# Hand-scheduled tail for the last two batches of the two-layer LoRA/MoE kernel, with a small reorder of the layer-0 factor products and a shorter warm-up

A Trainium2 kernel in raw Bass, reviewed for correctness before it was run.

## The reference

~~~python
import numpy as np
import jax
import jax.numpy as jnp
def _softmax(x, axis=-1):
    return jax.nn.softmax(x, axis=axis)
def _gelu(x):
    return jax.nn.gelu(x, approximate=True)
def _silu(x):
    return jax.nn.silu(x)
def _sigmoid(x):
    return jax.nn.sigmoid(x)
def _layernorm(x, axis=-1, eps=1e-05):
    m = jnp.mean(x, axis=axis, keepdims=True)
    v = jnp.var(x, axis=axis, keepdims=True)
    return (x - m) / jnp.sqrt(v + eps)
def _scatter_add(tgt, idx, src, axis=0):
    return tgt.at[idx].add(src)
def _segment_sum(src, seg, n):
    return jax.ops.segment_sum(src, seg, n)
kernel_name = 'mk_adaln_ffn_d2_seqx_r8_81d26d'
def setup_inputs(seed: int=0):
    np.random.seed(seed)
    _w = jnp.asarray
    def _rec_inputs():
        import jax
        import jax.numpy as jnp
        _rk = jax.random.key(seed)
        x = -0.000125 + 0.9999 * jax.random.normal(jax.random.fold_in(_rk, 1), (8, 128, 512), jnp.float32)
        _lenS = 128 - jax.random.randint(jax.random.fold_in(_rk, 7), (8,), 0, max(1, 128 // 4) + 1, jnp.int32)
        _lenS2 = 128 - jax.random.randint(jax.random.fold_in(_rk, 8), (8,), 0, max(1, 128 // 4) + 1, jnp.int32)
        itok_B_0_23 = jax.random.randint(jax.random.fold_in(_rk, 11), (8,), 0, 24, jnp.int32)
        itok_B_0_15 = jax.random.randint(jax.random.fold_in(_rk, 12), (8,), 0, 16, jnp.int32)
        return (x, itok_B_0_23, itok_B_0_15)
    x, itok_B_0_23, itok_B_0_15 = _rec_inputs()
    def _L0_cond_setup():
        import jax, jax.numpy as jnp
        import numpy as np
        R = 16
        ALPHA = 32
        SCALING = ALPHA / R
        SLOTS = 32
        IN_F = 512
        OUT_F = 512
        B, T = (8, 128)
        key = jax.random.key(seed)
        k1, k2, k3, k4, k5, k6 = jax.random.split(key, 6)
        x = jax.random.normal(k1, (B, T, IN_F), dtype=jnp.float32)
        adapter_mapping = jax.random.randint(k2, (B,), 0, SLOTS, dtype=jnp.int32)
        W = jax.random.normal(k3, (OUT_F, IN_F), dtype=jnp.float32) * 0.02
        b = jax.random.normal(k4, (OUT_F,), dtype=jnp.float32) * 0.02
        lora_As = jax.random.normal(k5, (SLOTS, IN_F, R), dtype=jnp.float32) * 0.02
        lora_Bs = jax.random.normal(k6, (SLOTS, R, OUT_F), dtype=jnp.float32) * 0.02
        return {'x': x, 'adapter_mapping': adapter_mapping, 'W': W, 'b': b, 'lora_As': lora_As, 'lora_Bs': lora_Bs}
    _L0_cond_all = _L0_cond_setup()
    _L0_cond_in = {k: v for k, v in _L0_cond_all.items() if k in ('W', 'b', 'lora_As', 'lora_Bs')}
    del _L0_cond_all
    def _L0_ffn_setup():
        import jax, jax.numpy as jnp
        import numpy as np
        LORA_R = 16
        SCALE = 16.0 / np.sqrt(16.0)
        NUM_EXPERTS = 4
        TOP_K = 2
        IN_F = 512
        OUT_F = 512
        key = jax.random.key(seed)
        k_x, k_a, k_b, k_r = jax.random.split(key, 4)
        x = jax.random.normal(k_x, (2, 256, IN_F), dtype=jnp.float32)
        A = jax.random.normal(k_a, (NUM_EXPERTS, LORA_R, IN_F), dtype=jnp.float32) * (1.0 / np.sqrt(IN_F))
        B = jax.random.normal(k_b, (NUM_EXPERTS, OUT_F, LORA_R), dtype=jnp.float32) * 0.02
        Wr = jax.random.normal(k_r, (NUM_EXPERTS, IN_F), dtype=jnp.float32) * 0.02
        return {'x': x, 'A': A, 'B': B, 'Wr': Wr}
    _L0_ffn_all = _L0_ffn_setup()
    _L0_ffn_in = {k: v for k, v in _L0_ffn_all.items() if k in ('A', 'B', 'Wr')}
    del _L0_ffn_all
    def _L1_cond_setup():
        import jax, jax.numpy as jnp
        import numpy as np
        MAX_LORAS = 16
        IN, OUT = (512, 512)
        B, S = (8, 256)
        key = jax.random.key(seed)
        k1, k2, k3 = jax.random.split(key, 3)
        x = jax.random.normal(k1, (B, S, IN), dtype=jnp.float32)
        adapter_ids = jax.random.randint(k2, (B,), 0, MAX_LORAS)
        weight = jax.random.normal(k3, (MAX_LORAS, OUT, IN), dtype=jnp.float32) * 0.02
        return {'x': x, 'adapter_ids': adapter_ids, 'weight': weight}
    _L1_cond_all = _L1_cond_setup()
    _L1_cond_in = {k: v for k, v in _L1_cond_all.items() if k in ('weight',)}
    del _L1_cond_all
    def _L1_ffn_setup():
        import jax, jax.numpy as jnp
        import numpy as np
        BATCH, TOK, DIM, OUT = (4, 256, 512, 512)
        E, R, TOP_K = (8, 16, 2)
        SCALING = 16.0 / R
        key = jax.random.key(seed)
        ks = jax.random.split(key, 6)
        return {'x': jax.random.normal(ks[0], (BATCH, TOK, DIM), dtype=jnp.float32), 'W_base': jax.random.normal(ks[1], (OUT, DIM), dtype=jnp.float32) / np.sqrt(DIM), 'b_base': jax.random.normal(ks[2], (OUT,), dtype=jnp.float32) * 0.01, 'W_gate': jax.random.normal(ks[3], (E, DIM), dtype=jnp.float32) * 0.01, 'A': jax.random.normal(ks[4], (E, R, DIM), dtype=jnp.float32) / np.sqrt(DIM), 'B': jax.random.normal(ks[5], (OUT, OUT // OUT * R * 0 + R), dtype=jnp.float32)[None].repeat(E, 0) * 0.0 + jax.random.normal(ks[5], (E, OUT, R), dtype=jnp.float32) * 0.02}
    _L1_ffn_all = _L1_ffn_setup()
    _L1_ffn_in = {k: v for k, v in _L1_ffn_all.items() if k in ('W_base', 'b_base', 'W_gate', 'A', 'B')}
    del _L1_ffn_all
    return {'x': x, 'itok_B_0_23': itok_B_0_23, 'itok_B_0_15': itok_B_0_15, 'L0_cond_W': _L0_cond_in['W'], 'L0_cond_b': _L0_cond_in['b'], 'L0_cond_lora_As': _L0_cond_in['lora_As'], 'L0_cond_lora_Bs': _L0_cond_in['lora_Bs'], 'L0_ffn_A': _L0_ffn_in['A'], 'L0_ffn_B': _L0_ffn_in['B'], 'L0_ffn_Wr': _L0_ffn_in['Wr'], 'L1_cond_weight': _L1_cond_in['weight'], 'L1_ffn_W_base': _L1_ffn_in['W_base'], 'L1_ffn_b_base': _L1_ffn_in['b_base'], 'L1_ffn_W_gate': _L1_ffn_in['W_gate'], 'L1_ffn_A': _L1_ffn_in['A'], 'L1_ffn_B': _L1_ffn_in['B']}
def reference(x, itok_B_0_23, itok_B_0_15, L0_cond_W, L0_cond_b, L0_cond_lora_As, L0_cond_lora_Bs, L0_ffn_A, L0_ffn_B, L0_ffn_Wr, L1_cond_weight, L1_ffn_W_base, L1_ffn_b_base, L1_ffn_W_gate, L1_ffn_A, L1_ffn_B):
    import jax
    import jax.numpy as jnp
    def _L0_cond_ref(x, adapter_mapping, W, b, lora_As, lora_Bs):
        import jax, jax.numpy as jnp
        import numpy as np
        R = 16
        ALPHA = 32
        SCALING = ALPHA / R
        SLOTS = 32
        IN_F = 512
        OUT_F = 512
        B, T = (8, 128)
        base_out = jnp.einsum('bti,oi->bto', x, W) + b
        A = lora_As[adapter_mapping]
        Bm = lora_Bs[adapter_mapping]
        lora_h = jnp.einsum('bti,bir->btr', x, A)
        lora_out = jnp.einsum('btr,bro->bto', lora_h, Bm)
        return base_out + lora_out * SCALING
    def _L0_ffn_ref(x, A, B, Wr):
        import jax, jax.numpy as jnp
        import numpy as np
        LORA_R = 16
        SCALE = 16.0 / np.sqrt(16.0)
        NUM_EXPERTS = 4
        TOP_K = 2
        IN_F = 512
        OUT_F = 512
        orig_shape = x.shape
        flat = x.reshape(-1, orig_shape[-1])
        logits = flat @ Wr.T
        topk_vals, topk_idx = jax.lax.top_k(logits, TOP_K)
        T = flat.shape[0]
        neg_inf = jnp.finfo(logits.dtype).min
        sparse = jnp.full_like(logits, neg_inf)
        rows = jnp.arange(T)[:, None]
        sparse = sparse.at[rows, topk_idx].set(topk_vals)
        gates = jax.nn.softmax(sparse, axis=-1)
        mid = jnp.einsum('tf,erf->ter', flat, A)
        all_deltas = jnp.einsum('ter,eor->teo', mid, B) * SCALE
        delta = jnp.sum(gates[:, :, None] * all_deltas, axis=1)
        return delta.reshape(*orig_shape[:-1], -1)
    def _L1_cond_ref(x, adapter_ids, weight):
        import jax, jax.numpy as jnp
        import numpy as np
        MAX_LORAS = 16
        IN, OUT = (512, 512)
        B, S = (8, 256)
        w = weight[adapter_ids]
        return jnp.einsum('bsi,boi->bso', x, w)
    def _L1_ffn_ref(x, W_base, b_base, W_gate, A, B):
        import jax, jax.numpy as jnp
        import numpy as np
        BATCH, TOK, DIM, OUT = (4, 256, 512, 512)
        E, R, TOP_K = (8, 16, 2)
        SCALING = 16.0 / R
        result = jnp.einsum('bnd,od->bno', x, W_base) + b_base
        logits = jnp.einsum('bnd,ed->bne', x, W_gate)
        probs = jax.nn.softmax(logits.astype(jnp.float32), axis=-1)
        top_p, top_i = jax.lax.top_k(probs, TOP_K)
        top_p = top_p / jnp.sum(top_p, axis=-1, keepdims=True)
        top_p = top_p.astype(x.dtype)
        route_w = jnp.sum(jax.nn.one_hot(top_i, E, dtype=x.dtype) * top_p[..., None], axis=-2)
        h = jnp.einsum('bnd,erd->bner', x, A)
        hw = h * route_w[..., None]
        delta = jnp.einsum('bner,eor->bno', hw, B)
        return result + delta * SCALING
    x = x + _L0_ffn_ref(_L0_cond_ref(x, itok_B_0_23, L0_cond_W, L0_cond_b, L0_cond_lora_As, L0_cond_lora_Bs), L0_ffn_A, L0_ffn_B, L0_ffn_Wr)
    x = x + _L1_ffn_ref(_L1_cond_ref(x, itok_B_0_15, L1_cond_weight), L1_ffn_W_base, L1_ffn_b_base, L1_ffn_W_gate, L1_ffn_A, L1_ffn_B)
    return x
_drawn_inputs = setup_inputs
def setup_inputs(seed=0):
    import zlib
    import numpy as np
    out = dict(_drawn_inputs(seed))
    spreads = {}
    factors = {'L1_ffn_b_base': 6.271, 'L1_ffn_W_gate': 7.686}
    for name, (base, spread) in spreads.items():
        noise = np.random.default_rng([zlib.crc32(name.encode()), seed]).standard_normal(out[name].shape)
        drawn = base * np.exp(spread * noise) if base else spread * noise
        out[name] = jnp.asarray(drawn.astype(out[name].dtype))
    for name, factor in factors.items():
        out[name] = (out[name] * factor).astype(out[name].dtype)
    return out
~~~

## The kernel before

This version passed the check below.

~~~python
import concourse.bass as bass
from concourse import mybir
from contextlib import ExitStack
def adaln_ffn_kernel(nc, xT_dram, base0_dram, probe0_dram, bias0_dram, lora_dram, up0_dram, cond1_dram,
                     mix1_dram, up1_dram, bias1_dram, slots_dram,
                     consts_dram, out_dram):
    fp32 = mybir.dt.float32
    fp32r = mybir.dt.float32r
    i32 = mybir.dt.int32
    ALU = mybir.AluOpType
    ACT = mybir.ActivationFunctionType
    AX = mybir.AxisListType
    P = 128
    NB, T, D = out_dram.shape
    K = D // P
    E0 = 4
    E1 = 8
    R = 16
    Q0 = E0 + E0 * R
    Q1 = E1 + E1 * R
    M1 = Q1 + D
    CA = M1 // 2
    OA = CA - Q1
    LR = P - 2 * R
    NP = NB // 2
    WARM = 4
    HB = NB // 2
    LORA_SCALE = 2.0
    FFN0_SCALE = 4.0
    ctx = ExitStack()
    with ctx:
        def sb(name, shape, dt=fp32):
            return ctx.enter_context(nc.sbuf_tensor(name, shape, dt))
        def sem(name):
            return ctx.enter_context(nc.semaphore(name))
        xT = sb("xT", [P, NB, K, T])
        x1T = sb("x1T", [P, NB, K, T])
        base0 = sb("base0", [P, K, D])
        probe0 = sb("probe0", [P, K, Q0])
        bias0 = sb("bias0", [P, K])
        lora = sb("lora", [P, NB, 2, K, R])
        loraB = sb("loraB", [P, K, NB, R])
        warm = sb("warm", [P, D])
        up0 = sb("up0", [E0 * R, D])
        slots = sb("slots", [1, 2 * NB], i32)
        C_ID, C_OWN, C_LOW0 = 0, P, P + 2
        C_LOW1 = C_LOW0 + E0 * E0
        C_EYE = C_LOW1 + E1 * E1
        consts = sb("consts", [P, C_EYE + Q0])
        ident = consts[:, C_ID:C_ID + P]
        own = consts[:, C_OWN:C_OWN + 2]
        low0 = consts[:, C_LOW0:C_LOW0 + E0 * E0]
        low1 = consts[:, C_LOW1:C_LOW1 + E1 * E1]
        eye0 = consts[:, C_EYE:C_EYE + Q0]
        foldT = sb("foldT", [Q0, D])
        bcol = sb("bcol", [P, 1])
        left0 = sb("left0", [P, NP, K, P])
        right0 = sb("right0", [P, NP, Q0])
        q0T = sb("q0T", [P, NP, 2, T])
        hw0 = sb("hw0", [T, NB, E0 * R])
        hw0T = sb("hw0T", [E0 * R, NB, T])
        mix1f = sb("mix1f", [P, K, M1])
        mix1h = sb("mix1h", [P, K, M1], fp32r)
        mix1l = sb("mix1l", [P, K, M1], fp32r)
        up1f = sb("up1f", [E1 * R, D])
        up1h = sb("up1h", [E1 * R, D], fp32r)
        up1l = sb("up1l", [E1 * R, D], fp32r)
        bias1 = sb("bias1", [P, D])
        cond1f = [sb(f"cond1f{s}", [P, K, D]) for s in range(2)]
        cond1h = [sb(f"cond1h{s}", [P, K, D], fp32r) for s in range(2)]
        cond1l = [sb(f"cond1l{s}", [P, K, D], fp32r) for s in range(2)]
        x1h = [sb(f"x1h{s}", [P, K, T], fp32r) for s in range(2)]
        x1l = [sb(f"x1l{s}", [P, K, T], fp32r) for s in range(2)]
        y_sb = [sb(f"y_sb{s}", [T, D]) for s in range(2)]
        yTh = [sb(f"yTh{s}", [P, K, T], fp32r) for s in range(2)]
        yTl = [sb(f"yTl{s}", [P, K, T], fp32r) for s in range(2)]
        x1n = sb("x1n", [T, NB, D])
        hw1 = [sb(f"hw1{s}", [T, E1 * R]) for s in range(2)]
        hw1Th = [sb(f"hw1Th{s}", [E1 * R, T], fp32r) for s in range(2)]
        hw1Tl = [sb(f"hw1Tl{s}", [E1 * R, T], fp32r) for s in range(2)]
        out_sb = [sb(f"out_sb{s}", [T, D]) for s in range(2)]
        def route_tiles(tag, nb, e):
            return {n: sb(f"{n}{tag}", [T, nb] + s) for n, s in dict(
                lg=[e], top=[1], low=[e], ex=[e], gt=[e, e], eq=[e, e], eqm=[e, e], ahead=[e, e],
                rank=[e], w=[e], total=[1], inv=[1], gate=[e]).items()}
        r0 = [route_tiles(f"_0{h}", HB, E0) for h in range(2)]
        r1 = route_tiles("_1", 1, E1)
        bank = [ctx.enter_context(nc.psum_tensor(f"bank{i}", [P, 512], fp32)) for i in range(8)]
        foldT_ps = bank[0][0:Q0, :]
        fold_ps = bank[1][:, 0:K * Q0].rearrange("p (k q) -> p k q", k=K)
        loraq_ps = bank[6][:, 0:Q0]
        bcol_ps = bank[6][0:Q0, Q0:Q0 + 1]
        q0T_ps = [bank[i][:, 0:2 * T] for i in (2, 3, 4, 7)]
        q0_ps = [bank[i][:, 0:HB * Q0].rearrange("p (b q) -> p b q", b=HB) for i in (5, 6)]
        hw0T_ps = [bank[1], bank[1]]
        delta0_ps = [[bank[2], bank[3]]] * (NP - 1) + [[bank[5], bank[6]]]
        x1n_ps = [bank[4], bank[7]]
        y_ps = bank[0]
        yT_ps = bank[1]
        hw1T_ps = bank[2]
        outA_ps = [bank[5][:, 0:CA], bank[6][:, 0:CA]]
        outB_ps = [bank[4][:, 0:CA], bank[7][:, 0:CA]]
        slots_in = sem("slots_in")
        probe0_in = sem("probe0_in")
        bias0_in = sem("bias0_in")
        base0_in = [sem(f"base0_in{k}") for k in range(K)]
        x_in = [sem(f"x_in{j}") for j in range(NP)]
        consts_in = sem("consts_in")
        up0_in = sem("up0_in")
        mix1_in = sem("mix1_in")
        up1_in = sem("up1_in")
        bias1_in = sem("bias1_in")
        cond1_in = [sem(f"cond1_in{s}") for s in range(2)]
        pad_zero = sem("pad_zero")
        loraB_ready = sem("loraB_ready")
        foldT_done = sem("foldT_done")
        foldT_ready = sem("foldT_ready")
        fold_done = sem("fold_done")
        left0_ready = sem("left0_ready")
        bcol_zero = sem("bcol_zero")
        warm_zero = sem("warm_zero")
        bcol_ready = sem("bcol_ready")
        loraq_done = sem("loraq_done")
        right0_ready = sem("right0_ready")
        q0T_done = sem("q0T_done")
        q0T_ready = sem("q0T_ready")
        q0_done = sem("q0_done")
        low0_ready = sem("low0_ready")
        ex0_ready = sem("ex0_ready")
        route0_step = sem("route0_step")
        hw0_ready = sem("hw0_ready")
        hw0T_done = sem("hw0T_done")
        hw0T_ready = sem("hw0T_ready")
        delta0_done = sem("delta0_done")
        x1T_ready = sem("x1T_ready")
        x1n_done = sem("x1n_done")
        x1n_ready = sem("x1n_ready")
        x1b_ready = sem("x1b_ready")
        const1_hi = sem("const1_hi")
        mix1_lo = sem("mix1_lo")
        up1_lo = sem("up1_lo")
        cond1_hi = sem("cond1_hi")
        cond1_lo = sem("cond1_lo")
        cond1_last_lo = sem("cond1_last_lo")
        x1_hi = sem("x1_hi")
        x1_lo = sem("x1_lo")
        y_done = sem("y_done")
        y_ready = sem("y_ready")
        yT_done = sem("yT_done")
        yT_hi = sem("yT_hi")
        yT_lo = sem("yT_lo")
        q1_done = sem("q1_done")
        route1_step = sem("route1_step")
        low1_ready = sem("low1_ready")
        ex1_ready = sem("ex1_ready")
        hw1_ready = sem("hw1_ready")
        hw1T_done = sem("hw1T_done")
        hw1T_hi = sem("hw1T_hi")
        hw1T_lo = sem("hw1T_lo")
        out_done = sem("out_done")
        out_ready = sem("out_ready")
        stored = [sem(f"stored{s}") for s in range(2)]
        lora_of = {"sp": range(6, 8), "act": range(0, 3), "pool": range(3, 6)}
        lora_in = {who: sem(f"lora_in_{who}") for who in lora_of}
        def load_lora(eng, who):
            for b in lora_of[who]:
                s = eng.value_load(slots[0:1, b:b + 1], min_val=0, max_val=lora_dram.shape[0] - 1)
                eng.dma_start(lora[:, b], lora_dram[bass.ds(s, 1)].rearrange("s p h k r -> p (s h) k r")
                              ).then_inc(lora_in[who], 16)
        block = ctx.enter_context(nc.Block())
        @block.sync
        def _(sp):
            sp.dma_start(slots[:], slots_dram).then_inc(slots_in, 16)
            sp.dma_start(probe0[:], probe0_dram).then_inc(probe0_in, 16)
            for k in range(K):
                sp.dma_start(base0[:, k], base0_dram[:, k]).then_inc(base0_in[k], 16)
            for j in range(NP):
                if j == 1:
                    sp.wait_ge(slots_in, 16)
                    load_lora(sp, "sp")
                sp.dma_start(xT[:, 2 * j:2 * j + 2], xT_dram[:, 2 * j:2 * j + 2]).then_inc(x_in[j], 16)
            sp.dma_start(up0[:], up0_dram).then_inc(up0_in, 16)
            def load_cond(b, p):
                s = sp.value_load(slots[0:1, bass.ds(NB + b, 1)], min_val=0, max_val=cond1_dram.shape[0] - 1)
                sp.dma_start(cond1f[p][:], cond1_dram[bass.ds(s, 1)].rearrange("s p k n -> p (s k) n")
                             ).then_inc(cond1_in[p], 16)
            load_cond(0, 0)
            sp.dma_start(mix1f[:], mix1_dram).then_inc(mix1_in, 16)
            load_cond(1, 1)
            sp.dma_start(up1f[:], up1_dram).then_inc(up1_in, 16)
            sp.dma_start(bias1[:], bias1_dram.to_broadcast([P, D])).then_inc(bias1_in, 16)
            with sp.Fori(1, NB // 2) as j:
                for p in range(2):
                    sp.wait_ge(cond1_last_lo, 2 * (2 * j + p - 1))
                    sp.wait_ge(cond1_lo, 2 * (2 * j + p - 1))
                    load_cond(2 * j + p, p)
        @block.gpsimd
        def _(pool):
            nc.gpsimd.memset(left0[:, :, :, Q0:LR], 0.0).then_inc(pad_zero, 1)
            pool.wait_ge(slots_in, 16)
            load_lora(pool, "pool")
            def x_lo(b, p):
                pool.wait_ge(x1_hi, b + 1)
                nc.gpsimd.tensor_tensor(x1l[p][:], x1T[:, bass.ds(b, 1)].rearrange("p b k t -> p (b k) t"),
                                        x1h[p][:].bitcast(fp32), ALU.subtract).then_inc(x1_lo, 1)
            def x1_bias(b):
                pool.wait_ge(x1n_ready, b + 1)
                nc.gpsimd.tensor_tensor(x1n[:, bass.ds(b, 1)].rearrange("p b n -> p (b n)"),
                                        x1n[:, bass.ds(b, 1)].rearrange("p b n -> p (b n)"),
                                        bias1[:], ALU.add).then_inc(x1b_ready, 1)
            def cond_lo(b, p):
                pool.wait_ge(cond1_hi, 2 * (b + 1))
                nc.gpsimd.tensor_tensor(cond1l[p][:, K - 1], cond1f[p][:, K - 1], cond1h[p][:, K - 1].bitcast(fp32),
                                        ALU.subtract).then_inc(cond1_last_lo, 2)
            cond_lo(0, 0)
            pool.wait_ge(const1_hi, 1)
            nc.gpsimd.tensor_tensor(mix1l[:, 0:K // 2], mix1f[:, 0:K // 2], mix1h[:, 0:K // 2].bitcast(fp32),
                                    ALU.subtract).then_inc(mix1_lo, 1)
            cond_lo(1, 1)
            pool.wait_ge(const1_hi, 3)
            nc.gpsimd.tensor_tensor(up1l[:], up1f[:], up1h[:].bitcast(fp32), ALU.subtract).then_inc(up1_lo, 1)
            pool.wait_ge(bias1_in, 16)
            x1_bias(0)
            with pool.Fori(1, NP) as j:
                for p in range(2):
                    pool.wait_ge(y_done, 2 * j + p - 1)
                    x_lo(2 * j + p, p)
                    cond_lo(2 * j + p, p)
                    x1_bias(2 * j + p - 1)
            x1_bias(NB - 1)
        @block.scalar
        def _(act):
            for p in range(2):
                act.sem_inc(stored[p], 16)
            act.dma_start(bias0[:], bias0_dram).then_inc(bias0_in, 16)
            act.dma_start(consts[:], consts_dram).then_inc(consts_in, 16)
            act.wait_ge(slots_in, 16)
            load_lora(act, "act")
            act.wait_ge(foldT_done, 1)
            nc.scalar.copy(foldT[:], foldT_ps).then_inc(foldT_ready, 1)
            act.wait_ge(fold_done, 1)
            nc.scalar.copy(left0[:, :, :, 0:Q0], fold_ps.rearrange("p (a k) q -> p a k q", a=1)
                           .to_broadcast([P, NP, K, Q0])).then_inc(left0_ready, 1)
            def cond_hi(j, p, half):
                b = 2 * j + p
                if half == 0:
                    act.wait_ge(cond1_in[p], 16 * (j + 1))
                    if not (isinstance(b, int) and b < 2):
                        act.wait_ge(y_done, b - 1)
                ks = slice(half * K // 2, (half + 1) * K // 2)
                nc.scalar.copy(cond1h[p][:, ks], cond1f[p][:, ks]).then_inc(cond1_hi, 1)
            def x_hi(j, p):
                b = 2 * j + p
                if isinstance(b, int) and b < 2:
                    act.wait_ge(x1T_ready, 2)
                else:
                    act.wait_ge(x1T_ready, 2 * NP)
                    act.wait_ge(y_done, b - 1)
                nc.scalar.copy(x1h[p][:], x1T[:, bass.ds(b, 1)].rearrange("p b k t -> p (b k) t")
                               ).then_inc(x1_hi, 1)
            def exp0(h):
                act.wait_ge(low0_ready, h + 1)
                nc.scalar.activation(r0[h]["ex"][:], r0[h]["low"][:], ACT.Exp).then_inc(ex0_ready, 1)
            def q0T_copy(j):
                act.wait_ge(q0T_done, j + 1)
                act.wait_ge(bcol_ready, 1)
                for p in range(2):
                    nc.scalar.activation(q0T[:, j, p], q0T_ps[j][:, p * T:(p + 1) * T], ACT.Identity,
                                         bias=bcol[:], scale=own[:, p:p + 1]).then_inc(q0T_ready, 1)
            def hw0T_copy(h):
                act.wait_ge(hw0T_done, h + 1)
                nc.scalar.copy(hw0T[:, h * HB:(h + 1) * HB],
                               hw0T_ps[h][0:E0 * R, :].rearrange("p (b t) -> p b t", b=HB)).then_inc(hw0T_ready, 1)
            def x1n_copy(b):
                act.wait_ge(x1n_done, b + 1)
                nc.scalar.copy(x1n[:, b], x1n_ps[b % 2][:]).then_inc(x1n_ready, 1)
            act.wait_ge(consts_in, 16)
            cond_hi(0, 0, 0)
            cond_hi(0, 0, 1)
            exp0(0)
            q0T_copy(2)
            hw0T_copy(0)
            q0T_copy(3)
            act.wait_ge(mix1_in, 16)
            for h in range(2):
                ks = slice(h * K // 2, (h + 1) * K // 2)
                nc.scalar.copy(mix1h[:, ks], mix1f[:, ks]).then_inc(const1_hi, 1)
            x_hi(0, 0)
            x1n_copy(0)
            exp0(1)
            x1n_copy(1)
            hw0T_copy(1)
            x_hi(0, 1)
            cond_hi(0, 1, 0)
            cond_hi(0, 1, 1)
            act.wait_ge(up1_in, 16)
            nc.scalar.copy(up1h[:], up1f[:]).then_inc(const1_hi, 1)
            x1n_copy(2)
            x1n_copy(3)
            def y_copy(b, p):
                act.wait_ge(y_done, b + 1)
                if not (isinstance(b, int) and b < 2):
                    act.wait_ge(yT_done, b - 1)
                nc.scalar.copy(y_sb[p][:], y_ps[:]).then_inc(y_ready, 1)
            def step(j, p, first=False, last=False, split=True, between=None):
                b = 2 * j + p
                jn, pn = (j, 1) if p == 0 else (j + 1, 0)
                if not first and not last:
                    hwT_hi(b - 1, 1 - p)
                act.wait_ge(yT_done, b + 1)
                nc.scalar.copy(yTh[p][:], yT_ps[:].rearrange("p (k t) -> p k t", k=K)).then_inc(yT_hi, 1)
                if last:
                    hwT_hi(b - 1, 1 - p)
                if between:
                    between()
                if split:
                    cond_hi(j + 1, p, 0)
                if not last:
                    y_copy(b + 1, pn)
                if split:
                    x_hi(j + 1, p)
                act.wait_ge(low1_ready, b + 1)
                nc.scalar.activation(r1["ex"][:], r1["low"][:], ACT.Exp).then_inc(ex1_ready, 1)
                if not first:
                    store(b - 1, 1 - p)
                if split:
                    cond_hi(j + 1, p, 1)
            def hwT_hi(b, p):
                act.wait_ge(hw1T_done, b + 1)
                nc.scalar.copy(hw1Th[p][:], hw1T_ps[:, 0:T]).then_inc(hw1T_hi, 1)
            def store(b, p):
                act.wait_ge(out_ready, 2 * (b + 1))
                act.dma_start(out_dram[bass.ds(b, 1)].rearrange("b t n -> t (b n)"), out_sb[p][:]
                              ).then_inc(stored[p], 16)
            def rest_of_x1n():
                for b in range(4, NB):
                    x1n_copy(b)
            y_copy(0, 0)
            step(0, 0, first=True, between=rest_of_x1n)
            step(0, 1)
            with act.Fori(1, NB // 2 - 1) as j:
                step(j, 0)
                step(j, 1)
            step(NB // 2 - 1, 0, split=False)
            step(NB // 2 - 1, 1, split=False, last=True)
            hwT_hi(NB - 1, 1)
            store(NB - 1, 1)
            for p in range(2):
                act.wait_ge(stored[p], 16 * (NB // 2 + 1))
        @block.vector
        def _(dve):
            TT = nc.vector.tensor_tensor
            nc.vector.memset(warm[:], 0.0).then_inc(warm_zero, 1)
            nc.vector.memset(bcol[:], 0.0).then_inc(bcol_zero, 1)
            for who, those in lora_of.items():
                dve.wait_ge(lora_in[who], 16 * len(those))
            nc.vector.tensor_copy(loraB[:], lora[:, :, 1].rearrange("p b k r -> p k b r")).then_inc(loraB_ready, 1)
            for p in range(2):
                nc.vector.tensor_copy(left0[:, :, :, LR + p * R:LR + (p + 1) * R], lora[:, p:NB:2, 0]
                                      ).then_inc(left0_ready, 1)
            dve.wait_ge(consts_in, 16)
            nc.vector.tensor_copy(right0[0:LR], eye0[0:LR].rearrange("p (a q) -> p a q", a=1)
                                  .to_broadcast([LR, NP, Q0])).then_inc(right0_ready, 1)
            dve.wait_ge(loraq_done, 1)
            dve.wait_ge(bcol_zero, 1)
            nc.vector.tensor_copy(bcol[0:Q0], bcol_ps).then_inc(bcol_ready, 1)
            for j in range(NP):
                nc.vector.tensor_scalar(right0[LR:P, j], loraq_ps[j * 2 * R:(j + 1) * 2 * R], LORA_SCALE, None,
                                        ALU.mult).then_inc(right0_ready, 1)
            dve.wait_ge(bcol_ready, 1)
            for j in range(2):
                dve.wait_ge(q0T_done, j + 1)
                nc.vector.scalar_tensor_tensor(q0T[:, j], q0T_ps[j].rearrange("p (b t) -> p b t", b=2), bcol[:],
                                               own.rearrange("p (b a) -> p b a", a=1).to_broadcast([P, 2, T]),
                                               ALU.add, ALU.mult).then_inc(q0T_ready, 2)
            def route(r, logits, nb, e, low, chain, at, low_ready, ex_ready, b):
                def after(n):
                    dve.wait_ge(chain, at + n)
                lj = logits.rearrange("p b (a j) -> p b a j", a=1).to_broadcast([T, nb, e, e])
                le = logits.rearrange("p b (e a) -> p b e a", a=1).to_broadcast([T, nb, e, e])
                if nb == 1:
                    pairs = "p b e j -> p (b e) j"
                    lowm = low.rearrange("p (e j) -> p e j", j=e)
                    nar = lambda t: t.rearrange(pairs)
                else:
                    lowm = low.rearrange("p (a m) -> p a m", a=1).to_broadcast([T, nb, e * e])
                    nar = lambda t: t.rearrange("p b e j -> p b (e j)")
                after(0)
                nc.vector.reduce_max(r["top"][:].rearrange("p b a -> p (b a)"), logits, AX.X).then_inc(chain, 1)
                TT(r["gt"][:], lj, le, ALU.is_gt).then_inc(chain, 1)
                TT(r["eq"][:], lj, le, ALU.is_equal).then_inc(chain, 1)
                after(1)
                TT(r["low"][:], logits, r["top"][:].to_broadcast([T, nb, e]), ALU.subtract).then_inc(low_ready, 1)
                after(3)
                TT(nar(r["eqm"][:]), nar(r["eq"][:]), lowm, ALU.mult).then_inc(chain, 1)
                after(4)
                TT(r["ahead"][:], r["gt"][:], r["eqm"][:], ALU.add).then_inc(chain, 1)
                after(5)
                nc.vector.reduce_sum(r["rank"][:].rearrange("p b e -> p (b e)"),
                                     r["ahead"][:].rearrange("p b e j -> p (b e) j"), AX.X).then_inc(chain, 1)
                after(6)
                dve.wait_ge(ex_ready, b + 1)
                nc.vector.scalar_tensor_tensor(r["w"][:], r["rank"][:], 2.0, r["ex"][:], ALU.is_lt, ALU.mult
                                               ).then_inc(chain, 1)
                after(7)
                nc.vector.reduce_sum(r["total"][:].rearrange("p b a -> p (b a)"), r["w"][:], AX.X).then_inc(chain, 1)
                after(8)
                nc.vector.reciprocal(r["inv"][:], r["total"][:]).then_inc(chain, 1)
                after(9)
            def route0(h):
                chain = 11 * h
                dve.wait_ge(q0_done, 2 * (h + 1))
                nc.vector.tensor_copy(r0[h]["lg"][:], q0_ps[h][:, :, 0:E0]).then_inc(route0_step, 1)
                route(r0[h], r0[h]["lg"][:], HB, E0, low0, route0_step, chain + 1, low0_ready, ex0_ready, h)
                nc.vector.scalar_tensor_tensor(r0[h]["gate"][:], r0[h]["w"][:], FFN0_SCALE,
                                               r0[h]["inv"][:].to_broadcast([T, HB, E0]),
                                               ALU.mult, ALU.mult).then_inc(route0_step, 1)
                dve.wait_ge(route0_step, chain + 11)
                TT(hw0[:, h * HB:(h + 1) * HB].rearrange("p b (e r) -> p b e r", r=R),
                   q0_ps[h][:, :, E0:Q0].rearrange("p b (e r) -> p b e r", r=R),
                   r0[h]["gate"][:].rearrange("p b (e a) -> p b e a", a=1).to_broadcast([T, HB, E0, R]),
                   ALU.mult).then_inc(hw0_ready, 1)
            def cond_lo(b, p, half):
                dve.wait_ge(cond1_hi, 2 * b + half + 1)
                if half == 0 and not (isinstance(b, int) and b < 2):
                    dve.wait_ge(y_done, b - 1)
                ks = slice(half * K // 2, (half + 1) * K // 2 - half)
                TT(cond1l[p][:, ks], cond1f[p][:, ks], cond1h[p][:, ks].bitcast(fp32), ALU.subtract
                   ).then_inc(cond1_lo, 1)
            def x_lo(b, p):
                dve.wait_ge(x1_hi, b + 1)
                TT(x1l[p][:], x1T[:, bass.ds(b, 1)].rearrange("p b k t -> p (b k) t"), x1h[p][:].bitcast(fp32),
                   ALU.subtract).then_inc(x1_lo, 1)
            def x1_pair(j):
                for c in range(2):
                    dve.wait_ge(delta0_done, 2 * j + c + 1)
                    at = lambda t: t[:, 2 * j:2 * j + 2, 2 * c:2 * c + 2].rearrange("p b k t -> p k b t")
                    TT(at(x1T), delta0_ps[j][c][:].rearrange("p (k b t) -> p k b t", k=2, b=2), at(xT),
                       ALU.add).then_inc(x1T_ready, 1)
            route0(0)
            cond_lo(0, 0, 0)
            cond_lo(0, 0, 1)
            x1_pair(0)
            x_lo(0, 0)
            route0(1)
            x1_pair(1)
            x_lo(1, 1)
            cond_lo(1, 1, 0)
            x1_pair(2)
            cond_lo(1, 1, 1)
            dve.wait_ge(const1_hi, 2)
            TT(mix1l[:, K // 2:K], mix1f[:, K // 2:K], mix1h[:, K // 2:K].bitcast(fp32), ALU.subtract
               ).then_inc(mix1_lo, 1)
            x1_pair(3)
            def hwT_lo(b, p):
                dve.wait_ge(hw1T_hi, b + 1)
                TT(hw1Tl[p][:], hw1T_ps[:, 0:T], hw1Th[p][:].bitcast(fp32), ALU.subtract).then_inc(hw1T_lo, 1)
            def finish(j, p):
                b = 2 * j + p
                dve.wait_ge(out_done, b + 1)
                dve.wait_ge(x1b_ready, b + 1)
                dve.wait_ge(stored[p], 16 * (j + 1))
                res = x1n[:, bass.ds(b, 1)].rearrange("p b n -> p (b n)")
                TT(out_sb[p][:, 0:OA], outA_ps[p][:, Q1:CA], res[:, 0:OA], ALU.add).then_inc(out_ready, 1)
                TT(out_sb[p][:, OA:D], outB_ps[p], res[:, OA:D], ALU.add).then_inc(out_ready, 1)
            ROUTE1 = 10
            def step(j, p, first=False, last=False, split=True):
                b = 2 * j + p
                pn = 1 - p
                if not first and not last:
                    hwT_lo(b - 1, pn)
                dve.wait_ge(yT_hi, b + 1)
                TT(yTl[p][:], yT_ps[:].rearrange("p (k t) -> p k t", k=K), yTh[p][:].bitcast(fp32), ALU.subtract
                   ).then_inc(yT_lo, 1)
                if last:
                    hwT_lo(b - 1, pn)
                if split:
                    cond_lo(b + 2, p, 0)
                if not first:
                    finish(j if p else j - 1, pn)
                dve.wait_ge(q1_done, b + 1)
                nc.vector.tensor_copy(r1["lg"][:, 0], outA_ps[p][:, 0:E1]).then_inc(route1_step, 1)
                route(r1, r1["lg"][:], 1, E1, low1, route1_step, ROUTE1 * b + 1, low1_ready, ex1_ready, b)
                if not (isinstance(b, int) and b < 2):
                    dve.wait_ge(hw1T_done, b - 1)
                nc.vector.scalar_tensor_tensor(
                    hw1[p][:].rearrange("p (e r) -> p e r", r=R),
                    outA_ps[p][:, E1:Q1].rearrange("p (e r) -> p e r", r=R), r1["inv"][:, 0],
                    r1["w"][:].rearrange("p a e -> p e a").to_broadcast([T, E1, R]), ALU.mult, ALU.mult
                    ).then_inc(hw1_ready, 1)
                if split:
                    cond_lo(b + 2, p, 1)
            step(0, 0, first=True)
            step(0, 1)
            with dve.Fori(1, NB // 2 - 1) as j:
                step(j, 0)
                step(j, 1)
            step(NB // 2 - 1, 0, split=False)
            step(NB // 2 - 1, 1, split=False, last=True)
            hwT_lo(NB - 1, 1)
            finish(NB // 2 - 1, 1)
        @block.tensor
        def _(pe):
            mm = nc.tensor.matmul
            pe.wait_ge(warm_zero, 1)
            for _ in range(WARM):
                mm(bank[3][:], warm[:, 0:P], warm[:], start=True, stop=True)
            pe.wait_ge(probe0_in, 16)
            for k in range(K):
                pe.wait_ge(base0_in[k], 16)
                last = mm(foldT_ps, probe0[:, k], base0[:, k], start=k == 0, stop=k == K - 1)
            last.then_inc(foldT_done, 1)
            pe.wait_ge(bias0_in, 16)
            for k in range(K):
                mm(bcol_ps, probe0[:, k], bias0[:, k:k + 1], start=k == 0, stop=k == K - 1)
            pe.wait_ge(foldT_ready, 1)
            pe.wait_ge(consts_in, 16)
            for k in range(K):
                last = nc.tensor.transpose(fold_ps[:, k], foldT[:, k * P:(k + 1) * P], ident[0:Q0, 0:Q0])
            last.then_inc(fold_done, 1)
            pe.wait_ge(loraB_ready, 1)
            for k in range(K):
                last = mm(loraq_ps, loraB[:, k].rearrange("p b r -> p (b r)"), probe0[:, k],
                          start=k == 0, stop=k == K - 1)
            last.then_inc(loraq_done, 1)
            pe.wait_ge(pad_zero, 1)
            pe.wait_ge(left0_ready, 3)
            def left_factors(j):
                pe.wait_ge(x_in[j], 16)
                for k in range(K):
                    m = mm(q0T_ps[j], left0[:, j, k], xT[:, 2 * j:2 * j + 2, k], start=k == 0, stop=k == K - 1)
                m.then_inc(q0T_done, 1)
            def right_factors(j):
                pe.wait_ge(right0_ready, 1 + NP)
                for p in range(2):
                    pe.wait_ge(q0T_ready, 2 * (j + 1))
                    m = mm(q0_ps[j // 2][:, (2 * j + p) % HB], q0T[:, j, p], right0[:, j], start=True, stop=True)
                m.then_inc(q0_done, 1)
            def hw0_transpose(h):
                pe.wait_ge(hw0_ready, h + 1)
                if h > 0:
                    pe.wait_ge(hw0T_ready, h)
                for b in range(HB):
                    m = nc.tensor.transpose(hw0T_ps[h][0:E0 * R, b * T:(b + 1) * T], hw0[:, h * HB + b], ident)
                m.then_inc(hw0T_done, 1)
            def x1_transpose(b):
                pe.wait_ge(x1T_ready, 2 * (b // 2 + 1))
                if b >= 2:
                    pe.wait_ge(x1n_ready, b - 1)
                else:
                    pe.wait_ge(q0T_ready, NB)
                for k in range(K):
                    m = nc.tensor.transpose(x1n_ps[b % 2][:, k * P:(k + 1) * P], x1T[:, b, k], ident)
                m.then_inc(x1n_done, 1)
            def delta0(j):
                pe.wait_ge(hw0T_ready, j // 2 + 1)
                for k in range(K):
                    if 0 < j < NP - 1 and k % 2 == 0:
                        pe.wait_ge(x1T_ready, 2 * (j - 1) + k // 2 + 1)
                    last = mm(delta0_ps[j][k // 2][:, k % 2 * 2 * T:(k % 2 + 1) * 2 * T], up0[:, k * P:(k + 1) * P],
                              hw0T[:, 2 * j:2 * j + 2], start=True, stop=True)
                    if k % 2:
                        last.then_inc(delta0_done, 1)
            def y_product(b, p, half):
                if half == 0:
                    pe.wait_ge(x1_lo, b + 1)
                    if not (isinstance(b, int) and b < 1):
                        pe.wait_ge(y_ready, b)
                pe.wait_ge(cond1_lo, 2 * b + half + 1)
                for k in range(half * K // 2, (half + 1) * K // 2):
                    if k == K - 1:
                        pe.wait_ge(cond1_last_lo, 2 * (b + 1))
                    mm(y_ps[:], x1h[p][:, k], cond1h[p][:, k], start=k == 0, stop=False)
                    mm(y_ps[:], x1h[p][:, k], cond1l[p][:, k], start=False, stop=False)
                    last = mm(y_ps[:], x1l[p][:, k], cond1h[p][:, k], start=False, stop=k == K - 1)
                    if k == K - 1:
                        last.then_inc(y_done, 1)
            def hw_transpose(b, p):
                pe.wait_ge(hw1_ready, b + 1)
                if not (isinstance(b, int) and b < 1):
                    pe.wait_ge(hw1T_lo, b)
                nc.tensor.transpose(hw1T_ps[:, 0:T], hw1[p][:], ident).then_inc(hw1T_done, 1)
            def low_rank(b, p):
                pe.wait_ge(hw1T_lo, b + 1)
                for ps, cols in ((outA_ps[p][:, Q1:CA], slice(0, OA)), (outB_ps[p], slice(OA, D))):
                    mm(ps, hw1Th[p][:], up1h[:, cols], start=False, stop=False, skip_group_check=True)
                    mm(ps, hw1Th[p][:], up1l[:, cols], start=False, stop=False, skip_group_check=True)
                    m = mm(ps, hw1Tl[p][:], up1h[:, cols], start=False, stop=True, skip_group_check=True)
                m.then_inc(out_done, 1)
            def step(j, p, first=False, last=False, between=None):
                b = 2 * j + p
                pn = 1 - p
                if not last:
                    y_product(b + 1, pn, 0)
                if not first and not last:
                    hw_transpose(b - 1, pn)
                pe.wait_ge(y_ready, b + 1)
                if not first:
                    pe.wait_ge(yT_lo, b)
                for k in range(K):
                    m = nc.tensor.transpose(yT_ps[:, k * T:(k + 1) * T], y_sb[p][:, k * P:(k + 1) * P], ident)
                m.then_inc(yT_done, 1)
                if last:
                    hw_transpose(b - 1, pn)
                else:
                    y_product(b + 1, pn, 1)
                if between:
                    between()
                if not first:
                    low_rank(b - 1, pn)
                pe.wait_ge(yT_lo, b + 1)
                if not (isinstance(b, int) and b < 2):
                    pe.wait_ge(out_ready, 2 * (b - 1))
                for ps, cols in ((outA_ps[p], slice(0, CA)), (outB_ps[p], slice(CA, M1))):
                    if first and cols.start:
                        pe.wait_ge(x1n_ready, NB)
                    for k in range(K):
                        mm(ps, yTh[p][:, k], mix1h[:, k, cols], start=k == 0, stop=False, skip_group_check=True)
                        mm(ps, yTh[p][:, k], mix1l[:, k, cols], start=False, stop=False, skip_group_check=True)
                        m = mm(ps, yTl[p][:, k], mix1h[:, k, cols], start=False, stop=k == K - 1,
                               skip_group_check=True)
                    if cols.start == 0:
                        m.then_inc(q1_done, 1)
            left_factors(0)
            left_factors(1)
            right_factors(0)
            right_factors(1)
            left_factors(2)
            left_factors(3)
            hw0_transpose(0)
            right_factors(2)
            pe.wait_ge(up0_in, 16)
            delta0(0)
            right_factors(3)
            delta0(1)
            x1_transpose(0)
            x1_transpose(1)
            y_product(0, 0, 0)
            y_product(0, 0, 1)
            hw0_transpose(1)
            x1_transpose(2)
            x1_transpose(3)
            delta0(2)
            delta0(3)
            def before_mix():
                for b in range(4, NB):
                    x1_transpose(b)
                pe.wait_ge(mix1_lo, 2)
                pe.wait_ge(up1_lo, 1)
                pe.wait_ge(x1T_ready, 2 * NP)
            step(0, 0, first=True, between=before_mix)
            step(0, 1)
            with pe.Fori(1, NB // 2 - 1) as j:
                step(j, 0)
                step(j, 1)
            step(NB // 2 - 1, 0)
            step(NB // 2 - 1, 1, last=True)
            hw_transpose(NB - 1, 1)
            low_rank(NB - 1, 1)
def kernel(x, itok_B_0_23, itok_B_0_15, L0_cond_W, L0_cond_b, L0_cond_lora_As, L0_cond_lora_Bs, L0_ffn_A, L0_ffn_B,
           L0_ffn_Wr, L1_cond_weight, L1_ffn_W_base, L1_ffn_b_base, L1_ffn_W_gate, L1_ffn_A, L1_ffn_B):
    import numpy as np
    import concourse.bacc as bacc
    from concourse import mybir
    from concourse.bass_utils import run_bass_kernel_spmd
    P = 128
    def rows(a):
        a = np.asarray(a)
        n, d = a.shape
        return np.ascontiguousarray(a.T.reshape(d // P, P, n).transpose(1, 0, 2))
    x = np.asarray(x)
    NB, T, D = x.shape
    K = D // P
    W = np.asarray(L0_cond_W)
    As, Bs = np.asarray(L0_cond_lora_As), np.asarray(L0_cond_lora_Bs)
    S, _, R = As.shape
    A0, B0, Wr = np.asarray(L0_ffn_A), np.asarray(L0_ffn_B), np.asarray(L0_ffn_Wr)
    A1, B1, Wg = np.asarray(L1_ffn_A), np.asarray(L1_ffn_B), np.asarray(L1_ffn_W_gate)
    V = np.asarray(L1_cond_weight)
    E0, E1 = Wr.shape[0], Wg.shape[0]
    def lower(e):
        return np.tile(np.tril(np.ones((e, e), np.float32), -1).reshape(1, e * e), (P, 1))
    own = np.ones((P, 2), np.float32)
    own[P - R:, 0] = 0
    own[P - 2 * R:P - R, 1] = 0
    arrays = {
        "xT": x.reshape(NB, T, K, P).transpose(3, 0, 2, 1),
        "base0": W.reshape(K, P, D).transpose(1, 0, 2),
        "probe0": rows(np.concatenate([Wr, A0.reshape(E0 * R, D)])),
        "bias0": np.asarray(L0_cond_b).reshape(K, P).T,
        "lora": np.stack([As.reshape(S, K, P, R).transpose(0, 2, 1, 3), Bs.reshape(S, R, K, P).transpose(0, 3, 2, 1)], 2),
        "up0": B0.transpose(0, 2, 1).reshape(E0 * R, D),
        "cond1": V.transpose(0, 2, 1).reshape(V.shape[0], K, P, D).transpose(0, 2, 1, 3),
        "mix1": rows(np.concatenate([Wg, A1.reshape(E1 * R, D), np.asarray(L1_ffn_W_base)])),
        "up1": B1.transpose(0, 2, 1).reshape(E1 * R, D),
        "bias1": np.asarray(L1_ffn_b_base).reshape(1, D),
        "slots": np.concatenate([np.asarray(itok_B_0_23), np.asarray(itok_B_0_15)]).reshape(1, 2 * NB),
        "consts": np.concatenate([np.eye(P, dtype=np.float32),
                                  own, lower(E0), lower(E1), np.eye(P, E0 + E0 * R, dtype=np.float32)], 1),
    }
    nc = bacc.Bacc("TRN2", target_bir_lowering=False, num_devices=1)
    ins, args = {}, []
    for name, a in arrays.items():
        a = np.ascontiguousarray(a)
        ins[f"{name}_dram"] = a
        args.append(nc.dram_tensor(f"{name}_dram", a.shape, mybir.dt.from_np(a.dtype), kind="ExternalInput").ap())
    args.append(nc.dram_tensor("out_dram", (NB, T, D), mybir.dt.float32, kind="ExternalOutput").ap())
    adaln_ffn_kernel(nc, *args)
    r = run_bass_kernel_spmd(nc, [ins], core_ids=[0])
    return r.results[0]["out_dram"]
~~~

## The change

The generic per-batch `step` on the scalar, vector and tensor engines loses its `last`/`split` special cases, and batches `NB - 2` and `NB - 1` are written out explicitly, except that the tensor engine still starts batch `NB - 2` with `step(NB // 2 - 1, 0, second=False)`. In the tail the tensor engine postpones the second half of batch 6's mix, starts batch 7's mix from the high part `yTh` alone, and puts batch 6's transpose inside that accumulation, so routing latency is hidden behind matmuls. The vector and scalar engines move `finish` and `store` of batch 6 off the critical path. At the front, `left_factors(2)` moves ahead of `right_factors(1)` to fill a wait, and one warm-up matmul is dropped.

~~~diff
--- before.py
+++ after.py
@@ -22,9 +22,9 @@
     CA = M1 // 2
     OA = CA - Q1
     LR = P - 2 * R
     NP = NB // 2
-    WARM = 4
+    WARM = 3
     HB = NB // 2
     LORA_SCALE = 2.0
     FFN0_SCALE = 4.0
     ctx = ExitStack()
@@ -301,31 +301,28 @@
                 act.wait_ge(y_done, b + 1)
                 if not (isinstance(b, int) and b < 2):
                     act.wait_ge(yT_done, b - 1)
                 nc.scalar.copy(y_sb[p][:], y_ps[:]).then_inc(y_ready, 1)
-            def step(j, p, first=False, last=False, split=True, between=None):
-                b = 2 * j + p
-                jn, pn = (j, 1) if p == 0 else (j + 1, 0)
-                if not first and not last:
-                    hwT_hi(b - 1, 1 - p)
+            def yT_hi_copy(b, p):
                 act.wait_ge(yT_done, b + 1)
                 nc.scalar.copy(yTh[p][:], yT_ps[:].rearrange("p (k t) -> p k t", k=K)).then_inc(yT_hi, 1)
-                if last:
+            def exp1(b):
+                act.wait_ge(low1_ready, b + 1)
+                nc.scalar.activation(r1["ex"][:], r1["low"][:], ACT.Exp).then_inc(ex1_ready, 1)
+            def step(j, p, first=False, between=None):
+                b = 2 * j + p
+                if not first:
                     hwT_hi(b - 1, 1 - p)
+                yT_hi_copy(b, p)
                 if between:
                     between()
-                if split:
-                    cond_hi(j + 1, p, 0)
-                if not last:
-                    y_copy(b + 1, pn)
-                if split:
-                    x_hi(j + 1, p)
-                act.wait_ge(low1_ready, b + 1)
-                nc.scalar.activation(r1["ex"][:], r1["low"][:], ACT.Exp).then_inc(ex1_ready, 1)
+                cond_hi(j + 1, p, 0)
+                y_copy(b + 1, 1 - p)
+                x_hi(j + 1, p)
+                exp1(b)
                 if not first:
                     store(b - 1, 1 - p)
-                if split:
-                    cond_hi(j + 1, p, 1)
+                cond_hi(j + 1, p, 1)
             def hwT_hi(b, p):
                 act.wait_ge(hw1T_done, b + 1)
                 nc.scalar.copy(hw1Th[p][:], hw1T_ps[:, 0:T]).then_inc(hw1T_hi, 1)
             def store(b, p):
@@ -340,11 +337,18 @@
             step(0, 1)
             with act.Fori(1, NB // 2 - 1) as j:
                 step(j, 0)
                 step(j, 1)
-            step(NB // 2 - 1, 0, split=False)
-            step(NB // 2 - 1, 1, split=False, last=True)
+            hwT_hi(NB - 3, 1)
+            yT_hi_copy(NB - 2, 0)
+            y_copy(NB - 1, 1)
+            store(NB - 3, 1)
+            yT_hi_copy(NB - 1, 1)
+            exp1(NB - 2)
+            hwT_hi(NB - 2, 0)
+            exp1(NB - 1)
             hwT_hi(NB - 1, 1)
+            store(NB - 2, 0)
             store(NB - 1, 1)
             for p in range(2):
                 act.wait_ge(stored[p], 16 * (NB // 2 + 1))
         @block.vector
@@ -463,22 +467,13 @@
                 res = x1n[:, bass.ds(b, 1)].rearrange("p b n -> p (b n)")
                 TT(out_sb[p][:, 0:OA], outA_ps[p][:, Q1:CA], res[:, 0:OA], ALU.add).then_inc(out_ready, 1)
                 TT(out_sb[p][:, OA:D], outB_ps[p], res[:, OA:D], ALU.add).then_inc(out_ready, 1)
             ROUTE1 = 10
-            def step(j, p, first=False, last=False, split=True):
-                b = 2 * j + p
-                pn = 1 - p
-                if not first and not last:
-                    hwT_lo(b - 1, pn)
+            def yT_low(b, p):
                 dve.wait_ge(yT_hi, b + 1)
                 TT(yTl[p][:], yT_ps[:].rearrange("p (k t) -> p k t", k=K), yTh[p][:].bitcast(fp32), ALU.subtract
                    ).then_inc(yT_lo, 1)
-                if last:
-                    hwT_lo(b - 1, pn)
-                if split:
-                    cond_lo(b + 2, p, 0)
-                if not first:
-                    finish(j if p else j - 1, pn)
+            def route1(b, p):
                 dve.wait_ge(q1_done, b + 1)
                 nc.vector.tensor_copy(r1["lg"][:, 0], outA_ps[p][:, 0:E1]).then_inc(route1_step, 1)
                 route(r1, r1["lg"][:], 1, E1, low1, route1_step, ROUTE1 * b + 1, low1_ready, ex1_ready, b)
                 if not (isinstance(b, int) and b < 2):
@@ -487,18 +482,32 @@
                     hw1[p][:].rearrange("p (e r) -> p e r", r=R),
                     outA_ps[p][:, E1:Q1].rearrange("p (e r) -> p e r", r=R), r1["inv"][:, 0],
                     r1["w"][:].rearrange("p a e -> p e a").to_broadcast([T, E1, R]), ALU.mult, ALU.mult
                     ).then_inc(hw1_ready, 1)
-                if split:
-                    cond_lo(b + 2, p, 1)
+            def step(j, p, first=False):
+                b = 2 * j + p
+                if not first:
+                    hwT_lo(b - 1, 1 - p)
+                yT_low(b, p)
+                cond_lo(b + 2, p, 0)
+                if not first:
+                    finish(j if p else j - 1, 1 - p)
+                route1(b, p)
+                cond_lo(b + 2, p, 1)
             step(0, 0, first=True)
             step(0, 1)
             with dve.Fori(1, NB // 2 - 1) as j:
                 step(j, 0)
                 step(j, 1)
-            step(NB // 2 - 1, 0, split=False)
-            step(NB // 2 - 1, 1, split=False, last=True)
+            hwT_lo(NB - 3, 1)
+            yT_low(NB - 2, 0)
+            finish(NB // 2 - 2, 1)
+            route1(NB - 2, 0)
+            yT_low(NB - 1, 1)
+            hwT_lo(NB - 2, 0)
+            route1(NB - 1, 1)
             hwT_lo(NB - 1, 1)
+            finish(NB // 2 - 1, 0)
             finish(NB // 2 - 1, 1)
         @block.tensor
         def _(pe):
             mm = nc.tensor.matmul
@@ -586,47 +595,55 @@
                     mm(ps, hw1Th[p][:], up1h[:, cols], start=False, stop=False, skip_group_check=True)
                     mm(ps, hw1Th[p][:], up1l[:, cols], start=False, stop=False, skip_group_check=True)
                     m = mm(ps, hw1Tl[p][:], up1h[:, cols], start=False, stop=True, skip_group_check=True)
                 m.then_inc(out_done, 1)
-            def step(j, p, first=False, last=False, between=None):
-                b = 2 * j + p
-                pn = 1 - p
-                if not last:
-                    y_product(b + 1, pn, 0)
-                if not first and not last:
-                    hw_transpose(b - 1, pn)
+            def y_transpose(b, p, first=False):
                 pe.wait_ge(y_ready, b + 1)
                 if not first:
                     pe.wait_ge(yT_lo, b)
                 for k in range(K):
                     m = nc.tensor.transpose(yT_ps[:, k * T:(k + 1) * T], y_sb[p][:, k * P:(k + 1) * P], ident)
                 m.then_inc(yT_done, 1)
-                if last:
+            first_cols, second_cols = slice(0, CA), slice(CA, M1)
+            def mix_chunk(ps, cols, p, k):
+                mm(ps, yTh[p][:, k], mix1h[:, k, cols], start=k == 0, stop=False, skip_group_check=True)
+                mm(ps, yTh[p][:, k], mix1l[:, k, cols], start=False, stop=False, skip_group_check=True)
+                return mm(ps, yTl[p][:, k], mix1h[:, k, cols], start=False, stop=k == K - 1,
+                          skip_group_check=True)
+            def banks_free(b):
+                if not (isinstance(b, int) and b < 2):
+                    pe.wait_ge(out_ready, 2 * (b - 1))
+            def mix_first(b, p):
+                pe.wait_ge(yT_lo, b + 1)
+                banks_free(b)
+                for k in range(K):
+                    m = mix_chunk(outA_ps[p], first_cols, p, k)
+                m.then_inc(q1_done, 1)
+            def mix_second(p):
+                for k in range(K):
+                    mix_chunk(outB_ps[p], second_cols, p, k)
+            def step(j, p, first=False, between=None, second=True):
+                b = 2 * j + p
+                pn = 1 - p
+                y_product(b + 1, pn, 0)
+                if not first:
                     hw_transpose(b - 1, pn)
-                else:
-                    y_product(b + 1, pn, 1)
+                y_transpose(b, p, first)
+                y_product(b + 1, pn, 1)
                 if between:
                     between()
                 if not first:
                     low_rank(b - 1, pn)
-                pe.wait_ge(yT_lo, b + 1)
-                if not (isinstance(b, int) and b < 2):
-                    pe.wait_ge(out_ready, 2 * (b - 1))
-                for ps, cols in ((outA_ps[p], slice(0, CA)), (outB_ps[p], slice(CA, M1))):
-                    if first and cols.start:
-                        pe.wait_ge(x1n_ready, NB)
-                    for k in range(K):
-                        mm(ps, yTh[p][:, k], mix1h[:, k, cols], start=k == 0, stop=False, skip_group_check=True)
-                        mm(ps, yTh[p][:, k], mix1l[:, k, cols], start=False, stop=False, skip_group_check=True)
-                        m = mm(ps, yTl[p][:, k], mix1h[:, k, cols], start=False, stop=k == K - 1,
-                               skip_group_check=True)
-                    if cols.start == 0:
-                        m.then_inc(q1_done, 1)
+                mix_first(b, p)
+                if first:
+                    pe.wait_ge(x1n_ready, NB)
+                if second:
+                    mix_second(p)
             left_factors(0)
             left_factors(1)
             right_factors(0)
+            left_factors(2)
             right_factors(1)
-            left_factors(2)
             left_factors(3)
             hw0_transpose(0)
             right_factors(2)
             pe.wait_ge(up0_in, 16)
@@ -652,10 +669,25 @@
             step(0, 1)
             with pe.Fori(1, NB // 2 - 1) as j:
                 step(j, 0)
                 step(j, 1)
-            step(NB // 2 - 1, 0)
-            step(NB // 2 - 1, 1, last=True)
+            step(NB // 2 - 1, 0, second=False)
+            y_transpose(NB - 1, 1)
+            mix_second(0)
+            pe.wait_ge(yT_hi, NB)
+            banks_free(NB - 1)
+            for k in range(K):
+                for part in (mix1h, mix1l):
+                    mm(outA_ps[1], yTh[1][:, k], part[:, k, first_cols], start=k == 0 and part is mix1h,
+                       stop=False, skip_group_check=True)
+            hw_transpose(NB - 2, 0)
+            pe.wait_ge(yT_lo, NB)
+            for k in range(K):
+                m = mm(outA_ps[1], yTl[1][:, k], mix1h[:, k, first_cols], start=False, stop=k == K - 1,
+                       skip_group_check=True)
+            m.then_inc(q1_done, 1)
+            mix_second(1)
+            low_rank(NB - 2, 0)
             hw_transpose(NB - 1, 1)
             low_rank(NB - 1, 1)
 def kernel(x, itok_B_0_23, itok_B_0_15, L0_cond_W, L0_cond_b, L0_cond_lora_As, L0_cond_lora_Bs, L0_ffn_A, L0_ffn_B,
            L0_ffn_Wr, L1_cond_weight, L1_ffn_W_base, L1_ffn_b_base, L1_ffn_W_gate, L1_ffn_A, L1_ffn_B):
~~~

## The check

The check is the build for the chip, then a run in the instruction-level simulator with its race detector on. The run must end, and the outputs must be finite and agree with the reference within bounds. The ways it can end:

A. it passes
B. a data race: two accesses to the same memory (SBUF, PSUM or DRAM) that nothing orders, a PSUM bank conflict among them
C. a semaphore race: a wait that different increments can meet, or an increment or clear that is not ordered with a wait and can change what the wait sees
D. deadlock or hang: instructions wait on each other for ever, whether the build finds the cycle, the simulator stops, or the run times out
E. NaN or inf turns up in an output or on the way
F. wrong values: finite, but they differ from the reference by more than the check allows
G. a read of memory that was never written or still holds another tile's data, or an access out of bounds
H. the build refuses the kernel: no space, an operand or instruction that the hardware rules do not allow, or a check of the builder such as low-precision accumulation
I. the chip stops the program with an error

## The review, before the run

Constants: NB=8, K=4, Q1=136, CA=324, OA=188. The loops run j=1,2 (b=2..5). Batches 6 and 7 form the new tail.

**Least trusted place: `q0T_ready`.** It has two producers: the vector engine adds 2 each for j=0 and j=1, and the scalar engine adds 1+1 each for j=2 and j=3. `right_factors(1)` waits for 4.
- Before, `left_factors(2)` came after that wait, so `q0T_done` could not reach 3 early. Now it can. If `q0T_copy(2)` ran then, 2 (DVE, j=0) + 2 (ACT, j=2) would meet the wait with `q0T[:, 1]` unwritten.
- What prevents it is the scalar order `exp0(0)` then `q0T_copy(2)`. `exp0(0)` waits `low0_ready` ≥ 1, produced by `route0(0)` after `dve.wait_ge(q0_done, 2 * (h + 1))`. That count of 2 needs `right_factors(1)` itself.
- So the scalar increments are ordered after the wait. `left_factors(2)` writes bank 4, which nobody used before, and needs only `x_in[2]` besides what was already awaited.

**Deadlock, tail.**
- PE `y_transpose(7)` needs `y_ready` 8 and `yT_lo` 7. ACT does `y_copy(7)` right after `yT_hi_copy(6)`, and DVE does `yT_low(6)` early.
- ACT `store(5)` waits `out_ready` 12. DVE `finish(5)` comes before `route1(6)` and needs `out_done` 6, from `low_rank(5)`, which PE issues before `mix_first(6)`.
- `route1(6)` needs `ex1_ready` 7. ACT reaches `exp1(6)` after `store(5)` and `yT_hi_copy(7)`, and neither needs `route1(6)` to finish.
- PE `hw_transpose(6)` needs `hw1_ready` 7, then `yT_lo` 8 from `yT_low(7)`, which needs only `yT_hi` 8. `low_rank(6)` needs `hw1T_lo` 7, which DVE issues before it waits for `q1_done` 8. No cycle.

**Counts.**
- `q1_done`, `hw1T_done`, `out_done` and `yT_done` end at 8, and `out_ready` at 16.
- `stored[p]` is 16 + 3·16 = 64 for `finish(3, p)`, and 80 at the end.
- `route1_step` gains 10 per batch, matching `ROUTE1`.

**PSUM.**
- Bank 5 (`outA_ps[0]`): `low_rank(6)` follows `hw1T_lo` 7, hence the last routing read of batch 6.
- Bank 4 (`outB_ps[0]`): the delayed `mix_second(0)` is covered by `banks_free(6)`, `out_ready` ≥ 10, so `finish(4)` is done.
- Banks 6 and 7: `banks_free(NB - 1)` waits 12, so `finish(5)` is done. While PE fills bank 6, DVE reads bank 5 or bank 1.
- Bank 1: `y_transpose(7)` waits `yT_lo` 7, after both readers.
- Bank 2: `hw_transpose(6)` and `hw_transpose(7)` wait `hw1T_lo` 6 and 7.
- Accumulation: only `start=k == 0 and part is mix1h` starts bank 6. The transpose inside the open group goes to bank 2, so it cannot clear bank 6's written bits.

**SBUF reuse.**
- `yTh[0]`/`yTl[0]` are read late by `mix_second(0)`, but no batch 8 overwrites them.
- `yTh[1]` is rewritten after `yT_done` 8, which follows batch 5's mix on PE. The high-only matmuls wait `pe.wait_ge(yT_hi, NB)`, and the low ones `yT_lo` 8.
- `hw1[1]` waits `hw1T_done` 6.
- The single `r1` set is safe: `hwT_lo(6)` precedes `route1(7)` and implies `hw1_ready` 7. `ex1_ready` 7 closes the read of `low`.
- `y_sb[1]` waits `yT_done` 6.
- `out_sb` is guarded by `stored`.

**Generic steps.** With `split` and `last` removed, b=0..5 issue the same instructions and waits as before. `x1n_ready` still separates `mix_first(0)` from `mix_second(0)`.

**Build and numerics.** Operand shapes are unchanged, and helpers are defined before they are called. Batch 7's first mix half sums the same twelve products in another order, which is rounding noise unless a gate is nearly tied. Dropping one warm-up matmul touches no result.

A 0.91, B 0.025, C 0.03, D 0.015, E 0.003, F 0.007, G 0.003, H 0.005, I 0.002

Forecast: A

## The result

The version passed the check.

## Why

The run passed, so every wait was met and no race was reported. The code shows why.

**`q0T_ready`.** `left_factors(2)` now comes before `right_factors(1)`, so `q0T_done` can reach 3 while the tensor engine still waits for `q0T_ready` 4.
- The scalar engine's `q0T_copy(2)` adds 2 to that semaphore. With the vector engine's 2 for j=0, it could meet the wait before `q0T[:, 1]` is written.
- `exp0(0)` stands before `q0T_copy(2)` on the scalar engine. It needs `low0_ready` from `route0(0)`, which waits `dve.wait_ge(q0_done, 2 * (h + 1))`.
- The second `q0_done` increment comes from `right_factors(1)`, so the scalar increments follow that wait. Moving `q0T_copy(2)` above `exp0(0)` would open the semaphore race (not run).

**Routing order in the tail.** The scalar engine runs `yT_hi_copy(NB - 1, 1)` before `exp1(NB - 2)`.
- The copy needs `yT_done` 8, so the tensor engine must issue `y_transpose(NB - 1, 1)` before `hw_transpose(NB - 2, 0)`. It does.
- In the opposite order, `hw_transpose` would wait for `hw1_ready` 7 and so for `exp1(NB - 2)`. That exponential would sit behind a copy waiting for the transpose queued behind `hw_transpose`, a deadlock (not run).

**Output order in the tail.** The vector engine runs `hwT_lo(NB - 1, 1)` before `finish(NB // 2 - 1, 0)`, and the scalar engine runs `hwT_hi(NB - 1, 1)` before `store(NB - 2, 0)`.
- The store needs `out_ready` 14 from that `finish`.
- With the store first, `finish` would sit behind `hwT_lo`, which needs the high copy queued behind the store. That too is a deadlock (not run).

**Split accumulation in bank 6.** Batch 7's eight high matmuls run, then `hw_transpose(NB - 2, 0)`, then four low matmuls.
- `start=k == 0 and part is mix1h` starts the bank once. With plain `start=k == 0`, the `mix1l` matmul at k=0 would overwrite the first high product and give wrong sums (not run).
- The transpose in between writes bank 2. The Trainium skill's PSUM page limits a start's clearing to the output's own bank and quadrants, so bank 6's partial sum survives.

**Deferred `mix_second(0)`.** It fills bank 4 after `y_transpose(NB - 1, 1)`.
- `banks_free(6)` inside `mix_first` already waited `out_ready` 10, so batch 4's `finish` has read the bank.
- `low_rank(NB - 2, 0)`, which accumulates onto it, is later in tensor-engine order. `yTh[0]` and `yTl[0]` stay intact because no batch 8 rewrites them.

**High and low operands.** High-only matmuls wait `pe.wait_ge(yT_hi, NB)`, and the low ones wait `pe.wait_ge(yT_lo, NB)`. Using `yTl[1]` under the first wait alone would race with `yT_low(NB - 1, 1)` (not run).

**Counts.** `stored[p]` starts at 16 and gains 16 for each of four stores. So `finish(3, p)` waits for 64 and the end waits for 80. `q1_done` still rises once per batch, because the tail carries its own `m.then_inc(q1_done, 1)`.

**Not settled.** The result gives no error margin. Summing batch 7 in another order could flip a nearly tied top-2 choice on other inputs. Whether the change is faster is not shown.

## On a chip

The skill's PSUM page says a bank and quadrant touched by two engines at once raises an error on the chip. The waits traced in the code keep engines apart there, but no chip run is shown. The tensor engine page says its clock rises only with sustained activity, so the effect of `WARM = 3` and of the new order on time is open.

## The review in hindsight

The forecast of A was right. The deciding step was taking `q0T_ready` as the least trusted place and tracing the scalar order: "`exp0(0)` waits `low0_ready` ≥ 1, produced by `route0(0)`", whose `q0_done` count "needs `right_factors(1)` itself". That closed the place where the reorder could otherwise have let one count be reached by two different producers.

The deadlock trace was sound as far as it went, but it stopped early. "No cycle." follows the line on `low_rank(6)` and `hw1T_lo` 7, and the last stretch is not traced. There `hwT_hi(NB - 1, 1)` precedes `store(NB - 2, 0)` on the scalar engine, and `hwT_lo(NB - 1, 1)` precedes `finish(NB // 2 - 1, 0)` on the vector engine. That stretch holds, but swapping the scalar pair alone would hang it (not run), so it deserved its own line.

The PSUM line "While PE fills bank 6, DVE reads bank 5 or bank 1" is also incomplete. The vector engine may read bank 2 in `hwT_lo(NB - 2, 0)` at that time too. This does no harm, since bank 2 is not bank 6.

## What to carry to other kernels

When a generic step is unrolled into a hand-ordered tail, write each engine's list side by side and follow every wait to the increment that meets it, to the very last store. When a producer moves ahead of a wait on a semaphore with several sources, check whether another source can now reach the count first. When an accumulation is split around other matmuls, check that exactly one matmul starts the bank and that whatever runs in between writes another bank.
